# A change to a kernel

A Trainium2 kernel in Tile. Each change is traced through the code before it is run; then its result is given, and at the end why.

## The inputs

From the reference program:

~~~python
kernel_name = 'mk_pixart_resid_d1_seqx_r4_b2ca75'
~~~

The reference program's inputs, by name, type and shape:

~~~text
x: float32 [2, 1024, 256]
cond_1024: float32 [2, 256]
ctx_1024: float32 [2, 77, 256]
L0_xcond_attn1_wq: float32 [256, 1024]
L0_xcond_attn1_wk: float32 [256, 1024]
L0_xcond_attn1_wv: float32 [256, 1024]
L0_xcond_attn1_wo: float32 [1024, 256]
L0_xcond_attn1_bo: float32 [256]
L0_xcond_attn2_wq: float32 [256, 1024]
L0_xcond_attn2_wk: float32 [256, 1024]
L0_xcond_attn2_wv: float32 [256, 1024]
L0_xcond_attn2_wo: float32 [1024, 256]
L0_xcond_attn2_bo: float32 [256]
L0_xcond_ff_w1: float32 [256, 2048]
L0_xcond_ff_b1: float32 [2048]
L0_xcond_ff_w2: float32 [1024, 256]
L0_xcond_ff_b2: float32 [256]
L0_xcond_norm1_w: float32 [256, 512]
L0_xcond_norm1_b: float32 [512]
L0_xcond_norm2_w: float32 [256, 512]
L0_xcond_norm2_b: float32 [512]
L0_xcond_norm3_w: float32 [256, 512]
L0_xcond_norm3_b: float32 [512]
L0_ffn_w1: float32 [1024, 256]
L0_ffn_b1: float32 [1024]
L0_ffn_w2: float32 [256, 1024]
L0_ffn_b2: float32 [256]
~~~

## The kernel

This version passes the check below. Parts that the changes do not touch are left out, as marked.

~~~python
from contextlib import ExitStack
import concourse.bass as bass
import concourse.tile as tile
from concourse import mybir
from concourse.masks import make_identity
from concourse._compat import with_exitstack
FP = mybir.dt.float32
BF = mybir.dt.bfloat16
I32 = mybir.dt.int32
AF = mybir.ActivationFunctionType
ALU = mybir.AluOpType
AX = mybir.AxisListType
ET = mybir.EngineType
P = 128
B, S, D = 2, 1024, 256
CTX = 77
H, DH = 16, 64
NP = H // 2
INNER = H * DH
DFF = 4 * D
F = 1024
NT = B * S // P
TB = S // P
# ... lines 24 to 26 left out
MAGIC = 12582912.0
@with_exitstack
def block_kernel(ctx: ExitStack, tc: tile.TileContext, a: dict, out: bass.AP):
# ... lines 30 to 36 left out
    const = ctx.enter_context(tc.tile_pool(name="const", bufs=1))
    small = ctx.enter_context(tc.tile_pool(name="small", bufs=2))
    hpool = ctx.enter_context(tc.tile_pool(name="hT", bufs=2))
    w8 = ctx.enter_context(tc.tile_pool(name="w8", bufs=2))
    dram = ctx.enter_context(
        tc.tile_pool(name="dram", bufs=1, space=bass.MemoryType.DRAM)
    )
    r_sb = const.tile([P, NT, D], FP, name="r_sb")
# ... lines 45 to 49 left out
    ones = const.tile([P, P], FP, name="ones")
    nc.gpsimd.memset(ones, 1.0)
# ... lines 52 to 58 left out
    def newton_first(dst, x):
        nc.vector.tensor_scalar(
            dst.bitcast(I32), x.bitcast(I32), -0.5, float(0x5F3759DF), ALU.mult, ALU.add
        )
    def newton_step(dst, x, t):
        nc.vector.tensor_tensor(t, dst, dst, ALU.mult)
        nc.vector.scalar_tensor_tensor(t, t, -0.5, x, ALU.mult, ALU.mult)
        nc.vector.scalar_tensor_tensor(dst, t, 1.5, dst, ALU.add, ALU.mult)
    def newton_rsqrt(dst, x, n):
        t = small.tile([P, n], FP, tag=f"nr{n}", name="nr")
        newton_first(dst, x)
        for _ in range(3):
            newton_step(dst, x, t)
    def normed(dst, src, mv, rstd, i):
        nc.vector.tensor_scalar(
            dst, src, mv[:, i, 0:1], rstd[:, i : i + 1], ALU.subtract, ALU.mult
        )
    class Norm:
        def __init__(self, n, b, xnp):
            self.n, self.b, self.xnp = n, b, xnp
            self.mv = small.tile([P, TB, 2], FP, tag="mv8", name="mv")
            self.r = small.tile([P, TB], FP, tag="r8", name="r8")
            self.nm = small.tile([P, TB], FP, tag="nm8", name="nm8")
            self.xn = {}
        def stats(self, t):
            st = small.tile([P, 6], FP, tag="st6", name="st")
            nc.vector.bn_stats(st, r_sb[:, self.b * TB + t, :])
            nc.vector.bn_aggr(self.mv[:, t, :], st)
        def root(self):
            w = small.tile([P, TB], FP, tag="w8", name="w8")
            nc.vector.tensor_scalar_add(w, self.mv[:, :, 1], EPS)
            newton_rsqrt(self.r, w, TB)
            nc.vector.scalar_tensor_tensor(
                self.nm, self.mv[:, :, 0], -1.0, self.r, ALU.mult, ALU.mult
            )
        def centred(self, t):
            half = t // 4
            if t % 4 == 0:
                self.xn[half] = self.xnp.tile([P, 4, D], FP, tag="xn", name="xn")
            nc.scalar.activation(
                self.xn[half][:, t % 4, :], r_sb[:, self.b * TB + t, :], AF.Identity,
                bias=self.nm[:, t : t + 1], scale=self.r[:, t : t + 1],
            )
# ... lines 102 to 110 left out
        def scaled(self, half, c, bank):
            nc.scalar.activation(
# ... lines 113 to 115 left out
                bias=scsh[:, self.n, 1, c, self.b : self.b + 1],
                scale=scsh[:, self.n, 0, c, self.b : self.b + 1],
            )
    def add_row(t, n, row):
# ... lines 120 to 122 left out
    SLOTS = TB // 2
# ... lines 124 to 126 left out
    with ExitStack() as sa:
# ... lines 128 to 132 left out
        sa.enter_context(
            tc.manual_schedule(engines={ET.PE, ET.DVE, ET.Activation, ET.Pool})
# ... lines 135 to 199 left out
        bo2 = load_row("xcond_attn2_bo", D)
# ... lines 201 to 225 left out
        def values(b, grp, t):
            if t == 0:
                vs[b, grp] = w8.tile([P, TB, 2 * P], FP, tag="v", name="v")
# ... lines 229 to 241 left out
        def back_to_tokens(b, grp, t):
            aT = aTs[b, grp]
            last = (b, grp) == (B - 1, NP // 2 - 1)
            po = two_banks("po_last")[:, :512] if last else piece_bank("po")
# ... lines 246 to 254 left out
            rv = r_sb[:, b * TB + t : b * TB + t + 2, :]
# ... lines 256 to 258 left out
        def scores(u, kb):
            b, pair, qh = place(u)
            sc = two_banks("sc")
            for j in range(2):
                rows = slice(j * DH, (j + 1) * DH)
                nc.tensor.matmul(
                    sc[:, j * 512 : (j + 1) * 512],
                    lhsT=kTs[b, pair][rows, kb * P : (kb + 1) * P],
                    rhs=qTs[b, pair][rows, qh * 512 : (qh + 1) * 512],
# ... lines 268 to 278 left out
        def max_transposed(u):
# ... lines 280 to 283 left out
            mcols[u] = small.tile([P, 8], FP, tag="mcol", name="mcol")
            nc.vector.tensor_reduce(
                mcols[u], mt.rearrange("q (n k) -> q n k", k=P), AX.X, ALU.max
# ... lines 287 to 296 left out
        def shifted(u, kb):
            nc.vector.tensor_tensor(sT[u, kb], sT[u, kb], mbs[u], ALU.subtract)
# ... lines 299 to 308 left out
        def times_v(u, kb):
            b, pair, qh = place(u)
            if kb == 0:
                pavs[u] = psx.tile([P, 512], FP, tag="av", name="pav")
            for j in range(2):
                at = pair % 2 * P + j * DH
                nc.tensor.matmul(
# ... lines 316 to 319 left out
                    stop=(kb == TB - 1),
                )
            del sT[u, kb]
        def home(u):
            b, pair, qh = place(u)
            return aTs[b, pair // 2][:, pair % 2, qh * 512 : (qh + 1) * 512]
        def evacuated(u):
            b, pair, qh = place(u)
            if pair % 2 == 0 and qh == 0:
                aTs[b, pair // 2] = w8.tile([P, 2, S], FP, tag="aT", name="aT")
            nc.scalar.copy(home(u), pavs.pop(u))
        def sums_by_ones(tot, src, start, stop):
            for j in range(2):
                nc.tensor.matmul(
                    tot[j * DH : (j + 1) * DH, :512],
                    lhsT=ones[:, :DH],
# ... lines 336 to 339 left out
        def summed(u):
            if u in paccs:
                tots[u] = two_banks("tot")
                sums_by_ones(tots[u], paccs.pop(u), True, True)
            rinvs[u] = p1.tile([P, 512], FP, tag="rinv", name="rinv")
            nc.scalar.copy(rinvs[u], tots.pop(u)[:, :512])
        def inverted(u, part):
            at = slice(part * P, (part + 1) * P)
            nc.vector.reciprocal(rinvs[u][:, at], rinvs[u][:, at])
        def normalised(u):
            nc.gpsimd.tensor_tensor(home(u), home(u), rinvs.pop(u), ALU.mult)
        h1T, mvs, rws, xns, pts = {}, {}, {}, {}, {}
        def first_stats(b, half):
            st = small.tile([P, 4, 6], FP, tag="st4", name="st")
            mv = mvs[b, half] = p1.tile([P, 4, 2], FP, tag="mv4", name="mv", bufs=4)
            rw = rws[b, half] = p1.tile([P, 3, 4], FP, tag="rw4", name="rw", bufs=4)
            for i in range(4):
                nc.vector.bn_stats(st[:, i, :], r_sb[:, b * TB + 4 * half + i, :])
                nc.vector.bn_aggr(mv[:, i, :], st[:, i, :])
            nc.vector.tensor_scalar(rw[:, 0, :], mv[:, :, 1], 1.0 + EPS, EPS * EPS, ALU.mult, ALU.add)
            nc.vector.tensor_scalar_add(rw[:, 1, :], mv[:, :, 1], EPS)
        def first_root(b, half):
# ... lines 362 to 364 left out
            nc.vector.scalar_tensor_tensor(
                rw[:, 2, :], mv[:, :, 0], -1.0, rw[:, 0, :], ALU.mult, ALU.mult
            )
        def first_xn(b, half, on_act):
            xn = xns[b, half] = xnp.tile([P, 4, D], FP, tag="xn", name="xn")
            mv, rw = mvs[b, half], rws[b, half]
            for i in range(4):
                src = r_sb[:, b * TB + 4 * half + i, :]
                if on_act:
                    nc.scalar.activation(
                        xn[:, i, :], src, AF.Identity,
                        bias=rw[:, 2, i : i + 1], scale=rw[:, 0, i : i + 1],
# ... lines 377 to 389 left out
        def first_T(b, half):
            pt = pts.pop((b, half))
            for c in range(DC):
                nc.scalar.activation(
# ... lines 394 to 396 left out
                    bias=scsh[:, 0, 1, c, b : b + 1],
                    scale=scsh[:, 0, 0, c, b : b + 1],
                )
        def first_y(b, half):
            for i in range(4):
                v = r_sb[:, b * TB + 4 * half + i, :]
                nc.gpsimd.tensor_scalar(
                    v, v, mvs[b, half][:, i, 0:1], rws[b, half][:, 1, i : i + 1],
                    ALU.subtract, ALU.mult,
# ... lines 406 to 426 left out
        REST = HALF - 4 * P
# ... lines 428 to 433 left out
        class CrossPair:
            def __init__(self, pair):
                self.pair = pair
                home, at = cross_home[pair % 2], 0
                def part(n):
# ... lines 439 to 441 left out
                self.w = {k: part(DC * P) for k in ("wk", "wv", "wq")}
                self.wo = part(D)
                self.kv, self.wqT = part(2 * KB), part(D)
                self.g, self.u = part(DC * KB), part(B * D)
                assert at <= GU
# ... lines 447 to 456 left out
            def keys_values(self):
                pk = piece_bank("pk2")
                for i, k in enumerate(("wk", "wv")):
# ... lines 460 to 536 left out
        norms, prs2, scs2 = {}, {}, {}
        HB = 4
        def cross_scores(n, half):
            b, qb = n // TB, n % TB
            hT = norms[1, b].hT
# ... lines 542 to 553 left out
        def cross_shifted(n, half):
            sc = scs2.pop((n, half))
# ... lines 556 to 558 left out
            m = small.tile([P, 2, HB], FP, tag="m8", name="m8")
            nc.vector.tensor_reduce(m, sv, AX.X, ALU.max)
            prs2[n, half] = p3.tile([P, 1024], FP, tag="sT", name="pr2")
            ph = prs2[n, half][:, :HALF].rearrange("p (h k) -> p h k", k=CTX)
            nc.vector.tensor_tensor(
# ... lines 564 to 566 left out
                ALU.subtract,
# ... lines 568 to 571 left out
        def cross_divided(n, half):
            ph = prs2[n, half][:, :HALF].rearrange("p (h k) -> p h k", k=CTX)
            tot = small.tile([P, 2 * HB], FP, tag="t8", name="t8")
            nc.vector.tensor_reduce(tot, ph, AX.X, ALU.add)
            nc.vector.reciprocal(tot, tot)
            nc.gpsimd.tensor_tensor(
                ph, ph, tot.unsqueeze(2).to_broadcast([P, 2 * HB, CTX]), ALU.mult
            )
        pT2s = {}
        def cross_turned(n, part):
            pt = psx.tile([P, 1024], FP, tag="mb", name="pt_a") if part == 0 else piece_bank("pt_b")
            i, w = 0, REST if part else P
            for half in range(2):
                for c in ([4] if part else range(4)):
# ... lines 586 to 591 left out
            t = pT2s[n, part] = p3.tile([P, 1024], FP, tag="sT", name="pT2")
            if part == 0:
# ... lines 594 to 598 left out
        def cross_out(n):
            b = n // TB
            po = psx.tile([P, 512], FP, tag="av", name="po2")
            for half in range(2):
                for c in range(5):
                    part, i, w = (1, half, REST) if c == 4 else (0, half * 4 + c, P)
                    nc.tensor.matmul(
                        po[:, :D],
                        lhsT=pT2s[n, part][:w, i * P : (i + 1) * P],
# ... lines 608 to 616 left out
        def norm_piece(n, b, half, c):
            bank = piece_bank("pt_n")
            norms[n, b].transposes(half, c, bank)
            norms[n, b].scaled(half, c, bank)
        def norm_begin(n, b):
            norms[n, b] = Norm(n, b, xnp)
        pieces, inner, extras = {}, {}, {}
        def at_slot(held, slot, *job):
            held.setdefault(slot, []).append(job)
        NG = B * NP // 2
        NS = NU * SLOTS
        for n in range(NG):
# ... lines 629 to 639 left out
            if n + 1 < NG:
                at_slot(extras, at + 1, load_pair, 2 * n + 2)
                at_slot(extras, at + 2, load_wv, n + 1)
                at_slot(extras, at + 8, load_pair, 2 * n + 3)
                at_slot(extras, at + 12, load_wo, n + 1)
# ... lines 645 to 649 left out
        extras[3] = [(first_y, 1, 1), (first_turned, 1, 1), (first_T, 1, 1), (add_row, TB, TB, bo1)]
# ... lines 651 to 655 left out
        for pair, x in enumerate(crosses):
            at_slot(extras, max(7, 12 * pair - 4), x.load)
            for job in ((x.keys_values,), (x.queries_turned,), (x.g_head, 0), (x.u_head, 0),
                        (x.g_head, 1), (x.u_head, 1)):
                at_slot(inner, next(slots), *job)
        first = 78
        at_slot(extras, first - 1, norm_begin, 1, 0)
        for t in range(TB):
            at_slot(extras, first + t, lambda t=t: norms[1, 0].stats(t))
            at_slot(extras, first + 9 + t, lambda t=t: norms[1, 0].centred(t))
            if t % 2:
                at_slot(extras, first + 18 + t, add_row, t - 1, 2, bo2)
        at_slot(extras, first + 8, lambda: norms[1, 0].root())
        for k in range(4):
            at_slot(inner, first + 18 + 2 * k, norm_piece, 1, 0, k // 2, k % 2)
        at_slot(extras, 112, load_g, 0)
        at_slot(extras, 112, load_u, 0)
# ... lines 673 to 692 left out
        add_row(0, TB, bo1)
        for slot in range(NS + 11):
# ... lines 695 to 700 left out
            for job in inner.pop(slot, []):
                job[0](*job[1:])
# ... lines 703 to 728 left out
            if slot == NS + 5:
                summed(NU - 1)
                for part in range(4):
                    inverted(NU - 1, part)
# ... lines 733 to 736 left out
            elif q == 3 and 0 <= u - 2 < NU - 1:
                inverted(u - 2, 1)
                if u - 2 == NU - 2:
                    for part in range(2, 4):
                        inverted(u - 2, part)
# ... lines 742 to 746 left out
            for job in extras.pop(slot, []):
                job[0](*job[1:])
            if slot == NS:
                cross_scores(0, 0)
                max_everywhere(u - 1)
                cross_shifted(0, 0)
                cross_exp(0, 0)
            if slot in (NS + 6, NS + 7):
                n = slot - NS - 6
                cross_turned(n, 0)
                cross_turned(n, 1)
                cross_added(n, cross_out(n))
            if slot in pieces:
                pieces[slot][0](*pieces[slot][1:])
# ... lines 761 to 784 stand in the diff
            nc.sync.dma_start(out=t, in_=g("xcond_ff_w1")[c * P : (c + 1) * P, :])
            ffw1.append(t)
        ffw2 = w8.tile([P, DFF // P, D], FP, tag="aT", name="ffw2")
        nc.sync.dma_start(out=ffw2, in_=g("xcond_ff_w2").rearrange("(c p) n -> p c n", p=P))
        w1T = w8.tile([P, DC, F], BF, tag="qT", name="w1T")
        w2T = w8.tile([P, F // P, D], BF, tag="qT", name="w2T")
        raws = {}
        for name in ("w1", "w2"):
            raws[name] = [
                p2.tile([P, 1024], FP, tag="kT" if name == "w1" else "pacc", name="raw")
                for _ in range(2)
            ]
            for i in range(2):
                if name == "w1":
                    src = g("ffn_w1").rearrange("(c p) d -> p c d", p=P)[:, 4 * i : 4 * i + 4, :]
                    dst = raws[name][i].rearrange("p (c d) -> p c d", d=D)
                else:
                    src = g("ffn_w2")[i * P : (i + 1) * P, :]
# ... lines 803 to 832 stand in the diff
            for i in range(8):
                if name == "w1":
                    at = i * D + k * P
                else:
                    at = i % 2 * F + (4 * k + i // 2) * P
                nc.tensor.transpose(pt[:, i, :], wq[:, at : at + P], ident_bf)
            if name == "w1":
                nc.scalar.copy(w1T[:, k, :], pt.rearrange("p f q -> p (f q)"))
            else:
                nc.scalar.copy(
# ... lines 843 to 853 stand in the diff
                cross_shifted(n, 0)
            cross_turned(n - 1, 0)
            if n < NT:
                cross_exp(n, 0)
                cross_divided(n, 0)
                cross_scores(n, 1)
# ... lines 860 to 865 stand in the diff
            po = cross_out(n - 1)
            if n - 1 == TB - 1:
                load_u(1)
            if n < NT:
                cross_divided(n, 1)
# ... lines 871 to 879 stand in the diff
    def bank_t(shape=(P, 512), dt=FP, name="t"):
        return pst.tile(list(shape), dt, tag="t", name=name)
    def bank_a(name="acc"):
# ... lines 883 to 888 stand in the diff
            self.steps.append((engine, us, fn, [s for s in after if s is not None], rank, ring))
            return len(self.steps) - 1
        def run(self, bufs):
            frees = {}
            for s, step in enumerate(self.steps):
                for a in step[3]:
                    if self.steps[a][5]:
                        frees.setdefault(a, []).append(s)
            taken = {ring: [] for ring in bufs}
            end, free = {}, dict.fromkeys(("PE", "ACT", "DVE", "POOL"), 0.0)
            left = set(range(len(self.steps)))
            def ready(s):
                engine, us, fn, after, rank, ring = self.steps[s]
                if any(a not in end for a in after):
                    return None
                need = list(after)
                if ring and len(taken[ring]) >= bufs[ring]:
                    old = frees[taken[ring][-bufs[ring]]]
# ... lines 907 to 913 stand in the diff
                for engine in free:
                    times = [
                        (ready(s), s) for s in left if self.steps[s][0] == engine
                    ]
                    times = [(t, s) for t, s in times if t is not None]
                    if times:
                        first = min(times)[0]
                        pick = min(
                            (self.steps[s][4], s) for t, s in times if t <= first + 1e-6
                        )[1]
                        if best is None or first < best[0]:
                            best = first, pick
                t, s = best
                engine, us, fn, after, rank, ring = self.steps[s]
# ... lines 928 to 930 left out
                end[s] = free[engine] = t + us
                left.remove(s)
    sw1, sw2 = sws["w1"], sws["w2"]
    with (
        tc.tile_pool(name="glu", bufs=2) as gp,
        tc.manual_schedule(engines={ET.PE, ET.DVE, ET.Activation, ET.Pool}),
    ):
        qb1 = load_row("ffn_b1", F, gp)
# ... lines 939 to 946 left out
        plan = Plan()
# ... lines 948 to 950 left out
        stats3 = [
            plan.add("DVE", 0.6, lambda t=t: norm3.stats(t), rank=50 + t) for t in range(TB)
        ]
        root3 = plan.add("DVE", 2.3, norm3.root, stats3, 60)
        turns3, centred3, quarter = [], [], []
        for t in range(TB):
            quarter.append(
                plan.add("ACT", 0.52, lambda t=t: norm3.centred(t), [root3] + turns3[-2:], 60 + t)
            )
            centred3.append(quarter[-1])
            if t % 4 == 3:
                for c in range(DC):
# ... lines 963 to 966 left out
                    m = plan.add("PE", 0.6, mm, quarter, 5, "t")
                    turns3.append(plan.add(
                        "ACT", 0.8,
                        lambda half=t // 4, c=c, turned=turned: norm3.scaled(
                            half, c, turned["bank"]
                        ),
                        [m], 60 + t,
                    ))
                quarter = []
        def residual(t):
            v = r_sb[:, t : t + 2, :]
            at = t % 4
            nc.gpsimd.tensor_tensor(v, v, xw[t - at][:, at : at + 2, :], ALU.add)
            add_row(t, 2, ffb2)
            if at and t + 6 < NT:
                load_again(t + 6)
        pre = {}
# ... lines 984 to 990 stand in the diff
            def begin(self):
                n = self.n
                def cell(tag):
                    return small.tile([P, 2], FP, tag=tag, name=tag, bufs=3)[:, :n]
                self.mv = small.tile([P, 2, 2], FP, tag="mv", name="mv", bufs=3)
                self.am, self.w, self.r = cell("am1"), cell("w12"), cell("r12")
                self.qs, self.inv1 = cell("qs1"), cell("inv1")
                self.ssq, self.am2, self.rms = cell("ssq"), cell("am2"), cell("rms")
                self.qs2, self.inv2 = cell("qs2"), cell("inv2")
                self.z = gp.tile([P, 2, D], FP, tag="z", name="z", bufs=3)
                self.qz = gp.tile([P, 2, D], BF, tag="qz", name="qz", bufs=3)
                self.root = small.tile([P, 2], FP, tag="root", name="root", bufs=3)[:, :n]
                self.hg, self.qh, self.hqT, self.bank = {}, {}, {}, {}
            def on_dve(self, i):
                return self.fast or i % 2 == 0
            def centred(self, i):
                rv = r_sb[:, self.t0 + i, :]
                st = small.tile([P, 6], FP, tag="st6", name="st")
                nc.vector.bn_stats(st, rv)
                nc.vector.bn_aggr(self.mv[:, i, :], st)
                nc.vector.tensor_scalar(
                    self.z[:, i, :], rv, self.mv[:, i, 0:1], None, ALU.subtract
                )
                nc.vector.tensor_reduce(
                    self.am[:, i : i + 1], self.z[:, i, :], AX.X, ALU.max,
                    apply_absolute_value=True,
                )
            def bias(self):
                v = r_sb[:, self.t0 : self.t0 + self.n, :]
                nc.gpsimd.tensor_tensor(
                    v, v, qb2.unsqueeze(1).to_broadcast([P, self.n, D]), ALU.add
                )
            def scale(self, qs, am, least):
                nc.vector.tensor_scalar_max(am, am, least)
                nc.vector.reciprocal(qs, am)
                nc.vector.tensor_scalar_mul(qs, qs, 127.0)
            def undo(self, first, waits, layer, rank):
                def cells():
# ... lines 1029 to 1038 stand in the diff
                    newton_first(r, x)
# ... lines 1040 to 1053 stand in the diff
                )
            def root2(self, w):
                nc.vector.tensor_scalar(w, w, 1.0 / F, EPS, ALU.mult, ALU.add)
            def times(self, i, src, scale):
                self.tmp = getattr(self, "tmp", {})
# ... lines 1059 to 1072 stand in the diff
                    for c in range(DC):
                        nc.tensor.transpose(
                            pt[:, i, c, :], self.qz[:, i, c * P : (c + 1) * P], ident_bf
                        )
            def keep_z(self):
                self.zT = gp.tile([P, 2, DC, P], BF, tag="zT", name="zT", bufs=3)
                nc.scalar.copy(self.zT[:, : self.n], self.pz[:, : self.n])
            def inner(self, i):
                pu = self.bank[i] = two_banks("pu1")
                for half in range(2):
                    for c in range(DC):
                        nc.tensor.matmul(
                            pu[:, half * 512 : (half + 1) * 512],
                            lhsT=self.zT[:, i, c, :],
                            rhs=w1T[:, c, half * 512 : (half + 1) * 512],
                            start=(c == 0),
                            stop=(c == DC - 1),
                        )
            def with_bias(self, i):
                self.hg[i] = gp.tile([P, F], FP, tag="hg", name="hg", bufs=5)
                nc.vector.scalar_tensor_tensor(
                    self.hg[i], self.bank[i], self.inv1[:, i : i + 1], qb1, ALU.mult, ALU.add
                )
            def gelu(self, i):
                nc.scalar.activation(self.hg[i], self.hg[i], AF.Gelu)
            def squares(self, i):
                sq = gp.tile([P, F], BF, tag="sq", name="sq", bufs=1)
# ... lines 1100 to 1102 left out
            def largest(self, i):
                nc.vector.tensor_reduce(
                    self.am2[:, i : i + 1], self.hg[i], AX.X, ALU.max, apply_absolute_value=True
                )
            def hidden(self, i):
                self.qh[i] = gp.tile([P, F], BF, tag="qh", name="qh", bufs=3)
                self.integers(i, self.qh[i])
            def turn_h(self, i):
                pt = self.bank[i] = bank_t((P, F // P, P), BF, "pt_q")
                for k in range(F // P):
                    nc.tensor.transpose(
                        pt[:, k, :], self.qh[i][:, k * P : (k + 1) * P], ident_bf
                    )
            def keep_h(self, i):
                self.hqT[i] = gp.tile([P, F // P, P], BF, tag="hqT", name="hqT", bufs=3)
                nc.scalar.copy(self.hqT[i], self.bank[i])
            def outer(self, i):
                po = self.bank[i] = bank_a("po4")
                for f in range(F // P):
                    nc.tensor.matmul(
                        po[:, :D],
                        lhsT=self.hqT[i][:, f, :],
                        rhs=w2T[:, f, :],
                        start=(f == 0),
                        stop=(f == F // P - 1),
                    )
            def done(self, i):
                t = self.t0 + i
                rv = r_sb[:, t, :]
                nc.vector.scalar_tensor_tensor(
                    rv, self.bank[i][:, :D], self.inv2[:, i : i + 1], rv, ALU.mult, ALU.add
                )
# ... lines 1135 to 1146 stand in the diff
                for i in range(n):
                    a = add(
                        "ACT", 0.45,
# ... lines 1150 to 1164 stand in the diff
                    g = add("ACT", 1.1, lambda i=i: self.gelu(i), hg[i:], r)
                    ax.append(add("DVE", 1.2, lambda i=i: self.largest(i), [g], r))
                    sq.append(
                        add("ACT", 1.25, lambda i=i: self.squares(i), [g, hg[i]], r + 0.5)
                    )
                qs2 = add("DVE", 0.6, lambda: self.scale(self.qs2, self.am2, LEAST2), ax, r)
                undo2 = self.undo(self.root2, sq + [qs2], 2, r + 0.6)
                for i in range(n):
                    a = add(
                        "ACT", 1.1,
# ... lines 1175 to 1187 stand in the diff
                self.t0, self.n = t0, n
                self.ge, self.pu, self.po = {}, {}, {}
            def begin(self):
                self.gT = gp.tile([P, FS, 512], FP, tag="gT", name="gT")
            def up(self, f):
                n, b = self.n * P, self.t0 // TB
                at0 = self.t0 % TB * P
                hT = (norms[2, 0] if b == 0 else norm3).hT
                pu = self.pu[f] = two_banks("pu")
                for k in range(2):
                    for c in range(DC):
                        at = k * DFF + f * P
                        nc.tensor.matmul(
                            pu[:, k * 512 : k * 512 + n],
                            lhsT=ffw1[c][:, at : at + P],
                            rhs=hT[:, c, at0 : at0 + n],
                            start=(c == 0),
                            stop=(c == DC - 1),
                        )
            def gelu(self, f):
                n = self.n * P
                ge = self.ge[f] = gp.tile([P, 512], FP, tag="ge", name="ge", bufs=3)
                nc.scalar.activation(
                    ge[:, :n], self.pu[f][:, 512 : 512 + n], AF.Gelu,
                    bias=vecT[:, 20 + f : 21 + f],
                )
            def gate(self, f):
                n = self.n * P
                nc.vector.scalar_tensor_tensor(
                    self.gT[:, f, :n], self.pu[f][:, :n], vecT[:, 12 + f : 13 + f],
                    self.ge[f][:, :n], ALU.add, ALU.mult,
                )
            def down(self, k):
                po = self.po[k] = bank_a("po3")
                for f in range(FS):
                    nc.tensor.matmul(
                        po[:, :D],
                        lhsT=self.gT[:, f, k * P : (k + 1) * P],
                        rhs=ffw2[:, f, :],
                        start=(f == 0),
                        stop=(f == FS - 1),
                    )
            def added(self, k):
                rv = r_sb[:, self.t0 + k, :]
                nc.vector.tensor_tensor(rv, self.po[k][:, :D], rv, ALU.add)
            def steps(self, rank, groups):
                n, r = self.n, self.t0
                add = plan.add
# ... lines 1236 to 1247 stand in the diff
                    o = add(
                        "PE", 3.42, lambda k=k: self.down(k), gates + [first], rank + 1 + (k + 0.7) / max(n, 4), "a"
                    )
                    added[r + k] = add(
                        "DVE", 0.42, lambda k=k: self.added(k), [o, pre[r + k]], r - 20
                    )
                for t, m in groups:
# ... lines 1255 to 1261 stand in the diff
      "attn2_wq", "attn2_wk", "attn2_wv", "attn2_wo", "attn2_bo",
      "ff_w1", "ff_b1", "ff_w2", "ff_b2",
      "norm1_w", "norm1_b", "norm2_w", "norm2_b", "norm3_w", "norm3_b"]
_INS = (["x", "cond_1024", "ctx_1024"] + ["L0_xcond_" + n for n in _X]
        + ["L0_ffn_w1", "L0_ffn_b1", "L0_ffn_w2", "L0_ffn_b2"])
def kernel(**inputs):
    import numpy as _np
    import concourse.bacc as _bacc
    import concourse.tile as _tile
    from concourse import mybir as _mybir
    from concourse.bass_utils import run_bass_kernel_spmd as _run
    nc = _bacc.Bacc("TRN2", target_bir_lowering=False, num_devices=1)
    arrays, args = {}, {}
    for name in _INS:
# ... lines 1276 to 1285 left out
~~~

## The check

Each version is built for the chip and then run in the instruction-level simulator with its race detector on. The run must end, and the outputs must be finite and agree with the reference within bounds. A version can fail by a data race, a semaphore race, a deadlock, NaN or inf, wrong values, a read of memory that it has not written, or a refusal by the build. The simulator fills memory that was never written with NaN and refuses most reads of bytes that still belong to an earlier tile. Tile gives a tile its slot at its first write; tiles of one tag take their slots in the order in which the code first writes them, while other ready work may be reordered; a deadlock over slots is found when the kernel is built. The race detector takes semaphore waits and drains, with what follows from them, as order. Queue order serves between TensorE's matmuls and transposes, except in the row-tile case below; on another engine it does not order a compute instruction's write after an earlier compute instruction's read, whatever the distance. It also counts as data races, when nothing orders them, two engines on one PSUM bank and 32-partition quadrant, reads included; two matmuls from different row tiles of one tiling mode into one bank and quadrant; and two Pool instructions in which different Q7 cores both read or both write the same 16 partitions, the cores being counted from each operand's start partition. A wait on an engine's compute instruction covers its earlier compute instructions. Most reads of SBUF or PSUM bytes last written under another tensor's name are refused, padding included.

## Change 1, to the kernel above

~~~diff
--- before.py
+++ after.py
@@ -761,24 +761,24 @@
             if q == 0 and 0 <= u - 1 < NU - 1:
                 max_everywhere(u - 1)
         assert not extras and not inner and max(pieces) < NS + 11
-        after = {}
+        mid, after = {}, {}
         norm_begin(1, 1)
         for t in range(TB):
             at_slot(after, 3 + t // 3, lambda t=t: norms[1, 1].stats(t))
         at_slot(after, 5, lambda: norms[1, 1].root())
         for t in range(TB):
-            at_slot(after, 5 + t // 4, lambda t=t: norms[1, 1].centred(t))
+            at_slot(after, 5, lambda t=t: norms[1, 1].centred(t))
         for k in range(4):
-            at_slot(after, 6 + k // 2, norm_piece, 1, 1, k // 2, k % 2)
-            at_slot(after, 7, add_row, TB + 2 * k, 2, bo2)
-        at_slot(after, 8, norm_begin, 2, 0)
+            at_slot((mid, after)[k % 2], 6 + k // 2, norm_piece, 1, 1, k // 2, k % 2)
+            at_slot(after, 13 + k // 2, add_row, TB + 2 * k, 2, bo2)
+        at_slot(after, 3, norm_begin, 2, 0)
         for t in range(TB):
-            at_slot(after, 8 + t // 2, lambda t=t: norms[2, 0].stats(t))
-        at_slot(after, 12, lambda: norms[2, 0].root())
+            at_slot(after, max(4, t + 2), lambda t=t: norms[2, 0].stats(t))
+        at_slot(after, 9, lambda: norms[2, 0].root())
         for t in range(TB):
-            at_slot(after, 12 + t // 4, lambda t=t: norms[2, 0].centred(t))
+            at_slot(after, 9 + t // 4, lambda t=t: norms[2, 0].centred(t))
         for k in range(4):
-            at_slot(after, 13 + k // 2, norm_piece, 2, 0, k // 2, k % 2)
+            at_slot((mid, after)[k % 2], 10 + k // 2, norm_piece, 2, 0, k // 2, k % 2)
         ffw1 = []
         for c in range(DC):
             t = w8.tile([P, 2 * DFF], FP, tag="v", name=f"ffw1_{c}")
@@ -803,30 +803,39 @@
                     dst = raws[name][i]
                 nc.sync.dma_start(out=dst, in_=src)
         sws, wqs8 = {}, {}
+        parts = {}
+        def ternary_sum(name, i):
+            if i == 0:
+                parts[name] = small.tile([P, 2], FP, tag="wpart", name="wpart")
+            nc.vector.tensor_reduce(
+                parts[name][:, i : i + 1], raws[name][i], AX.X, ALU.add,
+                apply_absolute_value=True,
+            )
+            if i:
+                nc.vector.tensor_tensor(
+                    parts[name][:, 0:1], parts[name][:, 0:1], parts[name][:, 1:2], ALU.add
+                )
         def ternary_scale(name):
-            part = small.tile([P, 2], FP, tag="wpart", name="wpart")
-            for i in range(2):
-                nc.vector.tensor_reduce(
-                    part[:, i : i + 1], raws[name][i], AX.X, ALU.add, apply_absolute_value=True
-                )
-            nc.vector.tensor_tensor(part[:, 0:1], part[:, 0:1], part[:, 1:2], ALU.add)
             pm = piece_bank("pm")
-            nc.tensor.matmul(pm[:, 0:1], lhsT=ones, rhs=part[:, 0:1], start=True, stop=True)
+            nc.tensor.matmul(
+                pm[:, 0:1], lhsT=ones, rhs=parts[name][:, 0:1], start=True, stop=True
+            )
             sw = sws[name] = const.tile([P, 1], FP, name="sw_" + name)
             nc.vector.tensor_scalar(sw, pm[:, 0:1], 1.0 / (F * D), 1e-5, ALU.mult, ALU.max)
-            inv = small.tile([P, 1], FP, tag="winv", name="winv")
+            inv = parts[name] = small.tile([P, 1], FP, tag="winv", name="winv")
             nc.vector.reciprocal(inv, sw)
             wqs8[name] = p2.tile([P, 2048], BF, tag="macc", name="wq")
-            for i in range(2):
-                t = raws[name][i]
-                nc.gpsimd.tensor_scalar(t, t, inv, 1.0, ALU.mult, ALU.min)
+        def ternary_clip(name, i, low):
+            t = raws[name][i]
+            if low:
                 nc.gpsimd.tensor_scalar(t, t, -1.0, MAGIC, ALU.max, ALU.add)
-        def ternary_round(name):
-            for i in range(2):
-                nc.vector.tensor_scalar(
-                    wqs8[name][:, i * 1024 : (i + 1) * 1024], raws[name][i], MAGIC, None,
-                    ALU.subtract,
-                )
+            else:
+                nc.gpsimd.tensor_scalar(t, t, parts[name], 1.0, ALU.mult, ALU.min)
+        def ternary_round(name, i):
+            nc.vector.tensor_scalar(
+                wqs8[name][:, i * 1024 : (i + 1) * 1024], raws[name][i], MAGIC, None,
+                ALU.subtract,
+            )
         def ternary_turned(name, k):
             wq = wqs8[name]
             pt = psx.tile([P, 8, P], BF, tag="f", name="pt_w")
@@ -843,11 +852,16 @@
                     w2T[:, 4 * k : 4 * k + 4, :].rearrange("p a d -> p (a d)"),
                     pt.rearrange("p f q -> p (f q)"),
                 )
-        for i, name in enumerate(("w1", "w2")):
-            at_slot(after, 10 + i, ternary_scale, name)
-            at_slot(after, 13 + i, ternary_round, name)
-            at_slot(after, 14 + i, ternary_turned, name, 0)
-            at_slot(after, 14 + i, ternary_turned, name, 1)
+        for k, name in enumerate(("w1", "w2")):
+            n = 3 + 4 * k
+            for i in range(2):
+                at_slot(after, n + i, ternary_sum, name, i)
+                at_slot(after, n + 2 + 2 * i, ternary_clip, name, i, False)
+                at_slot(after, n + 3 + 2 * i, ternary_clip, name, i, True)
+                at_slot(after, n + 4 + 2 * i, ternary_round, name, i)
+            at_slot(mid, n + 2, ternary_scale, name)
+            at_slot(after, (8, 13)[k], ternary_turned, name, 0)
+            at_slot((after, mid)[k], (9, 14)[k], ternary_turned, name, 1)
         for n in range(3, NT + 1):
             if n < NT:
                 cross_scores(n, 0)
@@ -860,6 +874,8 @@
                 cross_shifted(n, 1)
                 if n == TB - 1:
                     load_g(1)
+            for job in mid.pop(n, []):
+                job[0](*job[1:])
             cross_turned(n - 1, 1)
             if n < NT:
                 cross_exp(n, 1)
@@ -871,9 +887,7 @@
             cross_added(n - 1, po)
             for job in after.pop(n, []):
                 job[0](*job[1:])
-        for job in after.pop(NT + 1, []):
-            job[0](*job[1:])
-        assert not after
+        assert not mid and not after
     gu_stack.close()
     pst = ctx.enter_context(tc.tile_pool(name="pst", bufs=2, space=PSUM))
     psa = ctx.enter_context(tc.tile_pool(name="psa", bufs=2, space=PSUM))
@@ -883,6 +897,7 @@
         return psa.tile([P, 512], FP, tag="a", name=name)
     class Plan:
         LATENCY = 0.15
+        MARGIN = 0.5
         def __init__(self):
             self.steps, self.rings = [], {}
         def add(self, engine, us, fn, after=(), rank=0.0, ring=None):
@@ -907,7 +922,8 @@
                     if any(a not in end for a in old):
                         return None
                     need += old
-                late = (self.LATENCY * (self.steps[a][0] != engine) for a in need)
+                wait = self.MARGIN if engine == "PE" else self.LATENCY
+                late = (wait * (self.steps[a][0] != engine) for a in need)
                 return max([free[engine]] + [end[a] + l for a, l in zip(need, late)])
             while left:
                 best = None
@@ -984,7 +1000,7 @@
         for t in range(0, NT, 2):
             i = t - TB
             waits = centred3[i : i + 2] if i >= 0 else []
-            pre[t] = pre[t + 1] = plan.add("POOL", 2.8, lambda t=t: residual(t), waits, t)
+            pre[t] = pre[t + 1] = plan.add("POOL", 2.6, lambda t=t: residual(t), waits, t)
         class Group:
             def __init__(self, t0, n, fast):
                 self.t0, self.n, self.fast = t0, n, fast
@@ -1029,10 +1045,6 @@
                     if layer == 1:
                         return self.w, self.r, self.am, self.inv1, sw1
                     return self.ssq, self.rms, self.am2, self.inv2, sw2
-                def last():
-                    x, r, am, inv, sw = cells()
-                    nc.gpsimd.tensor_tensor(inv, am, r, ALU.mult)
-                    nc.gpsimd.tensor_scalar(inv, inv, 1.0 / 127.0, sw, ALU.mult, ALU.mult)
                 def begin():
                     x, r = cells()[:2]
                     first(x)
@@ -1040,14 +1052,23 @@
                 def step():
                     x, r = cells()[:2]
                     t = self.root
+                    if self.fast:
+                        newton_step(r, x, t)
+                        return
                     nc.gpsimd.tensor_tensor(t, r, r, ALU.mult)
                     nc.gpsimd.tensor_tensor(t, t, x, ALU.mult)
                     nc.gpsimd.tensor_scalar(t, t, -0.5, 1.5, ALU.mult, ALU.add)
                     nc.gpsimd.tensor_tensor(r, r, t, ALU.mult)
+                def last():
+                    x, r, am, inv, sw = cells()
+                    e = nc.vector if self.fast else nc.gpsimd
+                    e.tensor_tensor(inv, am, r, ALU.mult)
+                    e.tensor_scalar(inv, inv, 1.0 / 127.0, sw, ALU.mult, ALU.mult)
                 s = plan.add("DVE", 0.4, begin, waits, rank)
+                engine = "DVE" if self.fast else "POOL"
                 for _ in range(3):
-                    s = plan.add("POOL", 0.9, step, [s], rank)
-                return plan.add("POOL", 0.5, last, [s], rank)
+                    s = plan.add(engine, 0.6 if self.fast else 1.1, step, [s], rank)
+                return plan.add(engine, 0.4 if self.fast else 0.6, last, [s], rank)
             def root1(self, w):
                 nc.vector.tensor_scalar(
                     w, self.mv[:, : self.n, 1], 1.0 + EPS, EPS * EPS, ALU.mult, ALU.add
@@ -1059,14 +1080,14 @@
                 n = src.free_size()
                 t = self.tmp[i, n] = gp.tile([P, n], FP, tag=f"tmp{n}", name="tmp", bufs=2)
                 nc.scalar.activation(t, src, AF.Copy, scale=scale)
+            def clipped(self, i, n):
+                t = self.tmp[i, n]
+                nc.gpsimd.tensor_scalar(t, t, 127.0, -128.0, ALU.min, ALU.max)
             def integers(self, i, dst):
                 t = self.tmp.pop((i, dst.free_size()))
+                nc.vector.tensor_scalar(dst, t, MAGIC, MAGIC, ALU.add, ALU.subtract)
                 if self.on_dve(i):
-                    nc.vector.tensor_scalar(dst, t, MAGIC, MAGIC, ALU.add, ALU.subtract)
                     nc.vector.tensor_scalar(dst, dst, 127.0, -128.0, ALU.min, ALU.max)
-                else:
-                    nc.gpsimd.tensor_scalar(t, t, MAGIC, MAGIC, ALU.add, ALU.subtract)
-                    nc.gpsimd.tensor_scalar(dst, t, 127.0, -128.0, ALU.min, ALU.max)
             def turn_z(self):
                 pt = self.pz = bank_t((P, 2, DC, P), BF, "pt_z")
                 for i in range(self.n):
@@ -1135,12 +1156,13 @@
                 nc.sync.dma_start(out=ov[:, t, :], in_=rv)
             def steps(self, added):
                 n, r, add = self.n, -40 if self.fast else self.t0, plan.add
+                q_rank = -2.0
                 begun = add("DVE", 0.0, self.begin, [added[0]], self.t0, "g")
                 cen = [
-                    add("DVE", 1.3, lambda i=i: self.centred(i), [begun, added[i]], r)
+                    add("DVE", 1.45, lambda i=i: self.centred(i), [begun, added[i]], r)
                     for i in range(n)
                 ]
-                bias = add("POOL", 0.75 * n, self.bias, cen, r + 1)
+                bias = add("POOL", 0.65 * n, self.bias, cen, r + 1)
                 qs = add("DVE", 0.6, lambda: self.scale(self.qs, self.am, LEAST1), cen, r)
                 undo1 = self.undo(self.root1, [qs], 1, r + 0.6)
                 ints = []
@@ -1150,15 +1172,19 @@
                         lambda i=i: self.times(i, self.z[:, i, :], self.qs[:, i : i + 1]),
                         [qs], r, "tmp256",
                     )
+                    if not self.on_dve(i):
+                        a = [a, add("POOL", 0.5, lambda i=i: self.clipped(i, D), [a], r)]
+                    else:
+                        a = [a]
                     ints.append(add(
-                        *(("DVE", 0.5) if self.on_dve(i) else ("POOL", 1.0)),
-                        lambda i=i: self.integers(i, self.qz[:, i, :]), [a], r,
+                        "DVE", 0.5 if self.on_dve(i) else 0.3,
+                        lambda i=i: self.integers(i, self.qz[:, i, :]), a, r,
                     ))
-                tz = add("PE", 0.2 * n, self.turn_z, ints, -2, "t")
+                tz = add("PE", 0.2 * n, self.turn_z, ints, q_rank, "t")
                 kz = add("ACT", 0.1 + 0.25 * n, self.keep_z, [tz], r - 30)
                 ax, sq, hg = [], [], []
                 for i in range(n):
-                    m = add("PE", 0.9, lambda i=i: self.inner(i), [kz, undo1], -2, "s")
+                    m = add("PE", 0.9, lambda i=i: self.inner(i), [kz, undo1], q_rank, "s")
                     hg.append(
                         add("DVE", 1.3, lambda i=i: self.with_bias(i), [m], r - 20, "hg")
                     )
@@ -1175,13 +1201,17 @@
                         lambda i=i: self.times(i, self.hg[i], self.qs2[:, i : i + 1]),
                         [qs2, hg[i]], r, "tmp1024",
                     )
+                    if not self.on_dve(i):
+                        a = [a, add("POOL", 1.35, lambda i=i: self.clipped(i, F), [a], r)]
+                    else:
+                        a = [a]
                     q = add(
-                        *(("DVE", 1.05) if self.on_dve(i) else ("POOL", 2.7)),
-                        lambda i=i: self.hidden(i), [a], r, "qh",
-                    )
-                    th = add("PE", 0.6, lambda i=i: self.turn_h(i), [q], -2, "t")
+                        "DVE", 1.1 if self.on_dve(i) else 0.7, lambda i=i: self.hidden(i), a, r,
+                        "qh",
+                    )
+                    th = add("PE", 0.6, lambda i=i: self.turn_h(i), [q], q_rank, "t")
                     kh = add("ACT", 1.0, lambda i=i: self.keep_h(i), [th], r - 30, "hqT")
-                    o = add("PE", 1.0, lambda i=i: self.outer(i), [kh, undo2, bias], -2, "a")
+                    o = add("PE", 1.0, lambda i=i: self.outer(i), [kh, undo2, bias], q_rank, "a")
                     add("DVE", 0.5, lambda i=i: self.done(i), [o, begun], r - 20)
         class Piece:
             def __init__(self, t0, n):
@@ -1236,12 +1266,12 @@
                 gates, first = [], add("PE", 0.0, self.begin, [], rank, "gT")
                 for f in range(FS):
                     u = add(
-                        "PE", 0.86 * n, lambda f=f: self.up(f),
+                        "PE", max(0.86 * n, 1.55), lambda f=f: self.up(f),
                         [first] + (turns3 if r >= TB else []), rank + f / FS, "s",
                     )
-                    g = add("ACT", 0.1 + 0.12 * n, lambda f=f: self.gelu(f), [u], -9, "ge")
+                    g = add("ACT", 0.26 + 0.105 * n, lambda f=f: self.gelu(f), [u], -9, "ge")
                     gates.append(add(
-                        "DVE", 0.15 + 0.135 * n, lambda f=f: self.gate(f), [u, g], -9
+                        "DVE", 0.2 + 0.14 * n, lambda f=f: self.gate(f), [u, g], -9
                     ))
                 added = {}
                 for k in range(n):
@@ -1255,7 +1285,7 @@
                     Group(t, m, t + m == NT).steps([added[t + i] for i in range(m)])
         PIECES = [(0, 4), (4, 4), (8, 4), (12, 2), (14, 2)]
         for rank, (t0, n) in enumerate(PIECES):
-            Piece(t0, n).steps(float(rank), [(t, 2) for t in range(t0, t0 + n, 2)])
+            Piece(t0, n).steps(float(rank), [(t, min(2, t0 + n - t)) for t in range(t0, t0 + n, 2)])
         plan.run({"s": 2, "t": 2, "a": 2, "gT": 2, "ge": 3, "hg": 5, "tmp256": 2, "tmp1024": 2,
                   "qh": 3, "hqT": 3, "g": 3})
 _X = ["attn1_wq", "attn1_wk", "attn1_wv", "attn1_wo", "attn1_bo",
~~~

### Trace

1. Hunks in order.
 - Slots: a `mid` dict joins `after`. `norms[1,1].centred` all go to slot 5, `add_row` bo2 to 13 and 14, and norm (2,0) runs from slots 3 to 11.
 - Ternary weights: sum, clip and round are split per half `i`. They touch `raws` (tags `kT`, `pacc`), `wqs8` (tag `macc`), and `wpart` and `winv` in `small`.
 - Registration: new slots for sum, clip, round and turned.
 - Loop: `mid.pop(n)` runs before `cross_turned(n - 1, 1)`, and the tail `after.pop(NT + 1)` goes.
 - Plan: `MARGIN` for PE.
 - Costs: several estimates change.
 - `undo`: a DVE form when `self.fast`.
 - `clipped` is new on Pool, and `integers` is now wholly on DVE.
 - `steps`: the step costs and lists follow; the group size becomes `min(2, t0 + n - t)`.

2. Loop range. `for n in range(3, NT + 1)` with NT = 2*1024//128 = 16 runs n = 3..16. Slots used in `after` go from 3 to 14 and in `mid` from 5 to 14. All are popped, so `assert not mid and not after` holds.

3. Norm (1,1). Stats use slots 3 + t//3: 3,3,3,4,4,4,5,5. The root at 5 is registered after the stats, and the eight `centred` after the root. Pieces are mid 6 (half 0, c 0), after 6 (half 0, c 1), mid 7 and after 7 (half 1). Could two `xn` tiles live at once exceed the ring? The old list for slot 6 already had `centred(4..7)` ahead of half 0's pieces, and the earlier norm at slots 87 to 94 fills both halves before slot 96. Two slots are therefore already needed at once. `cross_scores(8, 0)` reads `norms[1, 1].hT` at n = 8, after slot 7. This closes.

4. Norm (2,0). `stats(t)` runs at max(4, t+2): 4,4,4,5,6,7,8,9. Does each follow its residual? `cross_added(n - 1, po)` precedes `after.pop(n)`, so tile t is complete at n = t+1, and t+2 is later. The root at 9 follows `stats(7)` in the same list. Centred is at 9 and 10, and pieces are at mid 10, after 10, mid 11, after 11. Its `hT` is first written at mid 10; the batch 0 `hT` was last needed by `cross_scores(7, ...)`. With `hpool` at bufs=2 that order gives a slot.

5. `add_row(TB + 2 * k, 2, bo2)` at 13 and 14 comes after `centred` at 5. It mixes with `cross_added(8..15)` on the same tiles, but both only add, and Tile orders the overlapping accesses to `r_sb`. `norm3` reads later. The values keep their sum.

6. Ternary w1: k = 0, n = 3. Sums at after 3 and 4; `ternary_scale` at mid 5, so `parts["w1"][:, 0:1]` holds the total before the matmul with `ones`. The scale then rebinds `parts[name] = inv`, which `ternary_clip(name, 0, False)` reads at after 5. The clip's second pass on half 0 is at 6 and `ternary_round("w1", 0)` at 7. For i = 1: clip False at 3+2+2 = 7, clip True at 3+3+2 = 8, `ternary_round("w1", 1)` at 3+4+2 = 9.

7. Where does the turn stand? `at_slot(after, (8, 13)[k], ternary_turned, name, 0)` puts w1's first turn at after 8. The second is `(after, mid)[0]` at slot 9, behind the round registered earlier for that slot. Does the turn at slot 8 need the second half? The reading line is `at = i * D + k * P` for `i in range(8)`, with D = 256 and k = 0: at = 0, 256, 512, 768, 1024, 1280, 1536, 1792. The last four lie in columns 1024..1919 of the `[P, 2048]` BF tile.

8. Who writes those columns? Only `wqs8[name][:, i * 1024 : (i + 1) * 1024]` in `ternary_round`, with i = 1, at slot 9. `wqs8[name]` is created in `ternary_scale` with no fill. In issue order the four transposes at slot 8 therefore read columns 1024 up before their write. Could Tile delay them? Tile derives dependencies from accesses already traced, and the write is traced later, so it becomes a write after the read and waits for the transposes. PE is also under `tc.manual_schedule`. Nothing makes the read wait for slot 9.

9. What is in those bytes? The tile takes a slot of tag `macc` in `p2`. Either an earlier tile of that tag last wrote them, and the read is refused, or they were never written. Both are a read of memory not written under this name. The copy `nc.scalar.copy(w1T[:, k, :], ...)` would carry the garbage on, but the refusal is met first, at the transpose.

10. Ternary w2: k = 1, n = 7. Sums at 7 and 8, scale mid 9, clips 9, 10, 11, 12, rounds 11 and 13. The turn for k = 0 is at after 13, registered after the round with i = 1; the second is mid 14. Its columns `i % 2 * F + ...` also span both halves, and here both are written first. Only w1 has the off-by-one slot.

11. Mid pieces. `piece_bank` tiles taken at mid are filled and drained within their own job (`transposes` then `scaled`; matmul then `tensor_scalar` and nothing later reads `pm`). They leave no open holder before `cross_turned(n - 1, 1)`. No cycle shows in the printed lines.

12. Plan. For `not on_dve`, `a = [a, clip]` passes both steps to the integers step, so `frees` of the `tmp` step holds the clip and the integers, matching who reads the tile. `clipped(i, D)` and `clipped(i, F)` use the keys `times` stored by `src.free_size()`, 256 and 1024. `integers` pops afterwards.

13. `undo` in the fast form calls `newton_step(r, x, self.root)`, with `t` and `r` both `[:, :n]`; the operands are SBUF fp32, legal on DVE. The last group (14, 2) alone is fast. The Pool operands of `clipped` are SBUF, as the Trainium skill's PSUM page demands of GpSimd. No new PSUM operand appears there.

14. Weighing. The one fault found is certain on every schedule: at slot 8 the w1 turn transposes columns 1024..1919 that `ternary_round("w1", 1)` writes only at slot 9. The build has no reason in view to refuse it, so the simulator should stop on that read, before any NaN or value comparison. The forecast is a read of memory that was not written for this tile.

Verdict before the run: it reads memory that it has not written, or goes out of bounds (chance of passing: 3 in 100).

### Result

The version produced NaN or inf.

~~~text
NonfiniteError: pt_w_5974 has 130 nan elements, 0.09918212890625%
~~~

## Trying a fix

Steps 7 and 8 found it. The 130 NaN elements in `pt_w_5974` fit stale fp32 bits read as BF: 65536 unrounded elements, half of them low halves, 1 in 256 with an all-ones exponent, about 128. The turn has to follow both rounds, so slot 9 serves.

~~~diff
--- before.py
+++ after.py
@@ -861,5 +861,5 @@
                 at_slot(after, n + 4 + 2 * i, ternary_round, name, i)
             at_slot(mid, n + 2, ternary_scale, name)
-            at_slot(after, (8, 13)[k], ternary_turned, name, 0)
+            at_slot(after, (9, 13)[k], ternary_turned, name, 0)
             at_slot((after, mid)[k], (9, 14)[k], ternary_turned, name, 1)
         for n in range(3, NT + 1):
~~~

At slot 9 `ternary_round("w1", 1)` is registered before both w1 turns, so all 2048 columns of `wqs8["w1"]` are written before the transposes. The w2 rounds, at 11 and 13, already precede their turns. Two turns in one list match the old schedule and add no tile. What remains is a second fault hidden behind the NaN, most likely in the reordered plan or among left-out ring sizes; none shows in the printed lines. Chance of passing: 88 in 100.

The patched version passed the check.

The pass confirms that both w1 turns may stand at slot 9, behind `ternary_round("w1", 1)`; the patched version was not run on a chip. The patch cures the fault and keeps the split by halves. It gives up the separate slot for w1's first turn, so both w1 turns share one list. Slot 10 for both turns is another place by the printed order, but it was not tried. The origin of the stale bits stays an inference.

## Why change 1 failed

The deciding rule is Tile's: dependencies follow traced order, so a write traced after a read only waits for that read. Before the change `ternary_round` wrote both halves of w1 in one job at slot 13, and both turns stood at slot 14, so every column had its write first. On a chip the failing order would also put stale bytes into `w1T` (not run).

The trace in hindsight. The real cause was found; the manner of failure was not. Steps 7 and 8 decided it.

Step 9, "the refusal is met first, at the transpose", is false: the message reports NaN elements in `pt_w`, the transposes' output. Step 14, "before any NaN or value comparison", is false for the same reason. Step 9's choice between stale and never-written bytes leans towards stale, since NaN fill would give far more than 130. The stated rule refuses most reads of bytes last written under another name, not all, and here NaN was reported; no printed line settles why.

Step 5's "both only add" and step 11's account of the norm pieces rest on left-out lines. The patched version keeps both parts of the schedule and passes, so neither is a fault for the check.

To carry over. When a job is split into parts and rescheduled by slot, list the columns each consumer reads and check that every part's write to them is issued before the read: in an earlier slot, in `mid` of the same slot when the read is in `after`, or earlier in the same list.
